# A change to a kernel

A Trainium2 kernel in raw Bass. Each change is traced through the code before it is run; then its result is given, and at the end why.

## The inputs

From the reference program:

~~~python
kernel_name = 'mk_seq_preln_d1_jaxref_r8_8492e7'
~~~

The reference program's inputs, by name, type and shape:

~~~text
L0_attn_x: float32 [2, 1024, 128]
L0_attn_h_filter: float32 [4, 128]
L0_attn_g_filter: float32 [4, 128]
L0_attn_h_synth: float32 [4, 128]
L0_attn_g_synth: float32 [4, 128]
L0_attn_norm_gamma: float32 [128]
L0_attn_norm_beta: float32 [128]
L0_ffn_gate_w: float32 [16, 128]
L0_ffn_up_w: float32 [16, 512, 128]
L0_ffn_up_b: float32 [16, 512]
L0_ffn_gw: float32 [16, 512, 128]
L0_ffn_gb: float32 [16, 512]
L0_ffn_down_w: float32 [16, 128, 512]
L0_ffn_down_b: float32 [16, 128]
L0_ffn_sh_gate_w: float32 [256, 128]
L0_ffn_sh_up_w: float32 [256, 128]
L0_ffn_sh_down_w: float32 [128, 256]
~~~

## The kernel

This version passes the check below. Parts that the changes do not touch are left out, as marked.

~~~python
from contextlib import ExitStack
import concourse.bass as bass
from concourse import mybir
ALU = mybir.AluOpType
ACT = mybir.ActivationFunctionType
AX = mybir.AxisListType
F32 = mybir.dt.float32
F16 = mybir.dt.float16
BF16 = mybir.dt.bfloat16
I32 = mybir.dt.int32
U32 = mybir.dt.uint32
U16 = mybir.dt.uint16
P = 128
LN_EPS = 1e-5
ATTN_EPS = 1e-6
HEAD = 8
def wavelet_attention_moe(nc, x, packed, weights, shared, down_b, out):
    NB, SEQ, C = x.shape
    TOK = NB * SEQ
    E, _, KINDS, FT, _ = weights.shape
    SHT = shared.shape[1] // KINDS
    CAP = -(-TOK * 2 // E)
    BLK = TOK // 256
    BPB = BLK // NB
    NT = TOK // P
    N1, N2 = SEQ // 2, SEQ // 4
    ROW = C + E
    GBUF = 7
    CH = CAP // P
    BITS = 30
    AHEAD = 13
    BETWEEN = (2, 2, 2, 2, 2, 2, 1, 1, 1, 1, 1, 1, 1, 0, 0, 0)
    LOW = 14
    HI = 16
    h_rows = nc.dram_tensor("h_rows", [TOK, ROW], F32)
    ctx = ExitStack()
    with ctx:
        ctx.enter_context(nc.allow_low_precision(reason="exact integers"))
        def sb(name, shape, dt=F32):
            return ctx.enter_context(nc.sbuf_tensor(name, shape, dt))
        def sem(name):
            return ctx.enter_context(nc.semaphore(name))
        bank = [ctx.enter_context(nc.psum_tensor(f"bank{i}", [P, 512], F32)) for i in range(8)]
        ident = sb("ident", [P, P])
        same8 = sb("same8", [P, P])
        same8_bf = sb("same8_bf", [P, P], BF16)
        earlier = sb("earlier", [P, P], BF16)
        pick = sb("pick", [P, 8])
        sel_lo = sb("sel_lo", [HI, P])
        token_no = sb("token_no", [P, 2 * P], F16)
        ident_h = sb("ident_h", [P, P], F16)
        digit = sb("digit", [P, HI, 8], F16)
        half_pow = sb("half_pow", [P, NT])
        consts = sb("consts", [P, packed.shape[1]])
# ... lines 55 to 64 left out
        sh_wT = sb("sh_wT", [P, 6, P])
# ... lines 66 to 70 left out
        x1 = sb("x1", [P, NT, C])
# ... lines 72 to 75 left out
        at = [0]
        def carve(n, base=None):
            if base is not None:
                at[0] = base
            a = area[:, at[0]:at[0] + n]
            at[0] += n
            return a
        xn_tok = carve(2048, 0).rearrange("p (i c) -> p i c", i=NT)
        xp = carve(4 * 514).rearrange("p (r b n) -> p r b n", r=2, b=NB)
        l1p = carve(2 * 516).rearrange("p (b n) -> p b n", b=NB)
        h1p = carve(2 * 514).rearrange("p (b n) -> p b n", b=NB)
        r1p = carve(2 * 514).rearrange("p (b n) -> p b n", b=NB)
        h2p = carve(2 * 258).rearrange("p (b n) -> p b n", b=NB)
        ap_ = carve(2 * 258).rearrange("p (b n) -> p b n", b=NB)
        one_hi = carve(2048, 0).bitcast(F16).rearrange("p (n a e) -> p n a e", a=HI, e=8)
        one_lo = carve(2048).bitcast(F16).rearrange("p (n b e) -> p n b e", b=HI, e=8)
        sel = carve(5 * 256).rearrange("p (k n) -> p k n", k=5)
        key = carve(3 * 128).bitcast(U16).rearrange("p (k n) -> p k n", k=3)
        bits = carve(512).bitcast(I32).rearrange("p (k n) -> p k n", k=2)
        carve(128)
        slot_i = carve(3 * 256).bitcast(I32).rearrange("p (k n) -> p k n", k=3)
        slot_h = carve(256).bitcast(F16).rearrange("p (k n) -> p k n", k=2)
        ext = carve(256)
        score2 = carve(256)
        slot_f = score2.bitcast(F16).rearrange("p (k n) -> p k n", k=2)
        xselT = carve(2 * CAP, 4104).rearrange("p (s n) -> p s n", s=2)
        hidden = carve(2 * FT * CAP).rearrange("p (s j n) -> p s j n", s=2, j=FT)
        eo = carve(2 * CH * C).rearrange("p (s c d) -> p s c d", s=2, c=CH)
        flat_hT = hT[:, :, :].rearrange("p i t -> p (i t)")
        flat_hrow = hrow[:, :, :].rearrange("p i t -> p (i t)")
# ... lines 106 to 108 left out
        vT = flat_hrow[:, 512:512 + 4 * 132].rearrange("p (k c) -> p k c", k=4)
        down_b_bc = x_tok
        junk = sb("junk", [P, 3, 256], BF16)
        sgate = sb("sgate", [P, 2, 512])
        SGB = 1024 // CAP
        sgate_e = sgate[:, :, :].rearrange("p t n -> p (t n)").rearrange("p (s n) -> p s n", n=CAP)
        UP_BANKS = [bank[i] for i in (0, 1, 2, 6, 7)]
        def up_bank(q):
            return UP_BANKS[q % len(UP_BANKS)]
        stats = sb("stats", [P, NT, 6])
        mean_var = sb("mean_var", [P, NT, 2])
        var_eps = sb("var_eps", [P, NT])
        rstd = sb("rstd", [P, NT])
        sum_var = sb("sum_var", [P, NT])
        shift = sb("shift", [P, NT])
        cnt = sb("cnt", [P, 8], BF16)
        neg_half8 = sb("neg_half8", [P, P], BF16)
        below = sb("below", [P, 256], BF16)
        search = sb("search", [P, 16])
        sh_hid = sb("sh_hid", [P, 2, 2, 512])
        sh_up = sb("sh_up", [P, 2, 512])
        sh_down = sb("sh_down", [P, 512])
        diag_c = sh_hid[:, :, :, :].rearrange("p s t n -> p (s t n)")[:, 0:10 * P].rearrange("p (k c) -> p k c", k=10)
        squares = sh_down[:, :].rearrange("p (t c) -> p t c", t=4)
        itab = sb("itab", [P, 32])
        itabT = sb("itabT", [HI, 256])
        rows = sb("rows", [P, 2, CH, 8], U32)
        s_x = [sem(f"s_x{h}") for h in range(2 * NB)]
# ... lines 137 to 203 left out
        s_shsil = sem("s_shsil")
        s_shhid = sem("s_shhid")
        s_shout = sem("s_shout")
        s_base = sem("s_base")
        s_store = sem("s_store")
        s_lasthid = sem("s_lasthid")
        s_lastbase = sem("s_lastbase")
        s_pos = sem("s_pos")
        s_posT = sem("s_posT")
        s_hot = sem("s_hot")
        s_tab = sem("s_tab")
        s_itab = sem("s_itab")
        s_itT = sem("s_itT")
        s_itTe = sem("s_itTe")
        s_spread = sem("s_spread")
        s_rows = sem("s_rows")
        s_gath = [sem(f"s_gath{i}") for i in range(GBUF)]
        s_xsT = sem("s_xsT")
        s_xs = sem("s_xs")
# ... lines 223 to 229 left out
        s_dve = sem("s_dve")
# ... lines 231 to 235 left out
        PHASE = ((1, 0), (0, 1), (1, 1), (0, 2))
        TAPS = (((0, 0), (1, 1), (2, 2)), ((3, 1), (4, 2)))
        def tap_sum(f, k):
            return (taps[:, 8 + 4 * f:9 + 4 * f], comb[:, f, 2:3], taps[:, 11 + 4 * f:12 + 4 * f],
                    comb[:, f, 0:1], comb[:, f, 1:2])[k]
        NORMS = [("x", 0), ("x", 1), ("x1", 0), ("x1", 1), ("x1", 2), ("x1", 3)]
        def norm_no(kind, g):
            return NORMS.index((kind, g)) + 1
        def norm_tiles_of(n):
            kind, g = NORMS[n - 1]
            return tiles(g) if kind == "x" else group(g)
        LAST = NT // 4 - 1
        def group(g):
            return slice(4 * g, 4 * g + 4)
        def psum_t(i):
            return bank[i // 4][:, (i % 4) * P:(i % 4 + 1) * P]
        def tiles(b):
            return slice(b * NT // NB, (b + 1) * NT // NB)
        ROUNDS = [b for b in range(BITS - LOW - 2, -1, -2)] + [b for b in range(LOW - 2, -1, -2)]
        PERIOD = 5
        EVEN_BANK = (bank[4], bank[7])
        ROUNDS_HIGH = (BITS - LOW) // 2
        def keys_of(r):
            return key[:, 0 if r < ROUNDS_HIGH else 2, :]
        block = ctx.enter_context(nc.Block())
        @block.sync
        def _(sp):
            def load_x(h):
                sp.dma_start(x_tok[:, 4 * h:4 * h + 4, :].rearrange("p (k r) c -> p k (r c)", r=2),
                             x_v[:, 2 * h:2 * h + 2, :]).then_inc(s_x[h], 16)
            load_x(0)
            load_x(1)
            sp.dma_start(consts[:, :], packed).then_inc(s_const, 16)
            load_x(2)
            load_x(3)
            sp.wait_ge(s_x[3], 16)
            sp.dma_start(sh_wT[:, :, :], shared).then_inc(s_shw, 16)
            for e in range(E):
                sp.dma_start(wT[:, e, :, :, :], weights[e]).then_inc(s_wT[e], 16)
            for b in range(NB):
                sp.wait_ge(s_hna, 1 + b)
                sp.wait_ge(s_hnv, 1 + b)
                sp.wait_ge(s_hrow, 1)
                sp.dma_start(h_v[:, b * BPB:(b + 1) * BPB, :],
                             hrow[:, tiles(b), :].rearrange("p (k r) c -> p k (r c)", r=2)).then_inc(s_hstore, 16)
            sp.dma_start(down_b_bc[:, :, :].rearrange("p e c -> p (e c)"),
                         down_b.rearrange("e c -> (e c)").partition_broadcast(P)).then_inc(s_db_in, 16)
            for n in range(NT // 4):
                if n < LAST:
                    sp.wait_ge(s_base, n + 1)
                else:
                    sp.wait_ge(s_lastbase, 1)
                sp.dma_start(out_v[:, 2 * n:2 * n + 2, :],
                             x1[:, 4 * n:4 * n + 4, :].rearrange("p (k r) c -> p k (r c)", r=2)).then_inc(s_store, 16)
            sp.wait_ge(s_hstore, 16 * NB)
            sp.wait_ge(s_store, 16 * (NT // 4))
            sp.wait_ge(s_scat, 16 * CH * E)
        @block.gpsimd
        def _(pool):
            step = [0]
            def link(ins):
                step[0] += 1
                ins.then_inc(s_pool, 1)
                pool.wait_ge(s_pool, step[0])
            link(pool.memset(ident[:, :], 0.0))
            pool.affine_select(out=ident[:, :], in_=ident[:, :], compare_op=ALU.not_equal, fill=1.0, base=0,
                               pattern=[[-1, P]], channel_multiplier=1).then_inc(s_ident, 1)
            pool.memset(half_pow[:, :], -0.5)
            pool.memset(xp[:, :, :, 0:1], 0.0)
# ... lines 305 to 312 left out
            link(pool.memset(same8[:, :], 1.0))
            link(pool.affine_select(out=same8[:, :], in_=same8[:, :], compare_op=ALU.is_ge, fill=0.0, base=0,
                                    pattern=[[-8, 16], [0, 8]], channel_multiplier=1))
            link(pool.affine_select(out=same8[:, :], in_=same8[:, :], compare_op=ALU.is_ge, fill=0.0, base=7,
                                    pattern=[[8, 16], [0, 8]], channel_multiplier=-1))
            pool.tensor_copy(ident_h[:, :], ident[:, :])
            pool.tensor_copy(same8_bf[:, :], same8[:, :])
            pool.tensor_scalar(neg_half8[:, :], same8[:, :], -0.5, 0.0, ALU.mult, ALU.add)
            pool.memset(cnt[:, 4:6], 0.0)
            pool.memset(cnt[:, 6:7], float(P))
            pool.affine_select(out=earlier[:, :], in_=same8[:, :], compare_op=ALU.is_ge, fill=0.0, base=-1,
                               pattern=[[1, P]], channel_multiplier=-1)
            link(pool.memset(sel_lo[:, :], 1.0))
            link(pool.affine_select(out=sel_lo[:, :], in_=sel_lo[:, :], compare_op=ALU.is_ge, fill=0.0, base=0,
                                    pattern=[[1, P]], channel_multiplier=-8))
            link(pool.affine_select(out=sel_lo[:, :], in_=sel_lo[:, :], compare_op=ALU.is_ge, fill=0.0, base=7,
                                    pattern=[[-1, P]], channel_multiplier=8))
            pool.iota(digit[:, :, :], pattern=[[1, HI], [0, 8]], base=0, channel_multiplier=0,
                      allow_small_or_imprecise_dtypes=True)
            pool.iota(token_no[:, :], pattern=[[1, 2], [256, BLK], [0, E]], base=0, channel_multiplier=2,
                      allow_small_or_imprecise_dtypes=True).then_inc(s_masks, 1)
            def norm_scale(n):
                w = norm_tiles_of(n)
                pool.wait_ge(s_stats, n)
                pool.tensor_tensor(rstd[:, w], var_eps[:, w], half_pow[:, w], ALU.pow).then_inc(s_rstd, 1)
            def sum_scale(g):
                pool.wait_ge(s_sq, g + 1)
                link(pool.tensor_scalar(sum_var[:, group(g)], sum_var[:, group(g)], 1.0, LN_EPS, ALU.mult, ALU.add))
                pool.tensor_tensor(sum_var[:, group(g)], sum_var[:, group(g)], half_pow[:, group(g)],
                                   ALU.pow).then_inc(s_sumrstd, 1)
            norm_scale(norm_no("x", 0))
            norm_scale(norm_no("x", 1))
            sum_scale(0)
            sum_scale(1)
            norm_scale(norm_no("x1", 0))
            sum_scale(2)
            norm_scale(norm_no("x1", 1))
            sum_scale(3)
            norm_scale(norm_no("x1", 2))
            norm_scale(norm_no("x1", 3))
            def shared_add(n):
                pool.wait_ge(s_shdn, n + 1)
                for k in range(4):
                    x1_k = x1[:, 4 * n + k, :]
                    last = pool.tensor_tensor(x1_k, sh_down[:, k * P:(k + 1) * P], x1_k, ALU.add)
                last.then_inc(s_base, 1)
            for n in range(LAST):
                for t in range(SHT):
                    pool.wait_ge(s_shsil, SHT * n + t + 1)
                    pool.wait_ge(s_shupe, SHT * n + t + 1)
                    if n >= 2:
                        pool.wait_ge(s_shout, n - 1)
                    for k in range(0, 512, P):
                        last = pool.tensor_tensor(sh_hid[:, n % 2, t, k:k + P], sh_up[:, t, k:k + P], sgate[:, t, k:k + P],
                                                  ALU.mult)
                    last.then_inc(s_shhid, 1)
                if n:
                    shared_add(n - 1)
            shared_add(LAST - 1)
            def gather(e, c):
                g, k = divmod(e, 8)
                if e % 8 == 0 and c == 0:
                    pool.wait_ge(s_rows, g + 1)
                if e >= GBUF and c == 0:
                    pool.wait_ge(s_eo, CH * (e - GBUF + 1))
                pool.indirect_dma_start(out=gath[:, e % GBUF, c, :], out_offset=None, in_=h_rows[:, :],
                                        in_offset=bass.IndirectOffsetOnAxis(ap=rows[:, g, c, k:k + 1], axis=0),
                                        ).then_inc(s_gath[e % GBUF], 16)
            def scatter(e):
                g, k = divmod(e, 8)
                if e == 0:
                    pool.wait_ge(s_store, 16 * (NT // 4))
                else:
                    pool.wait_ge(s_scat, 16 * CH * e)
                for c in range(CH):
                    pool.wait_ge(s_eo, CH * e + c + 1)
                    pool.indirect_dma_start(out=out_rows, in_=eo[:, e % 2, c, :], in_offset=None,
                                            out_offset=bass.IndirectOffsetOnAxis(ap=rows[:, g, c, k:k + 1], axis=0),
                                            compute_op=ALU.add).then_inc(s_scat, 16)
# ... lines 392 to 400 left out
        def weigh(act, e):
            act.wait_ge(s_eb, e + 1)
            for c in range(CH):
                act.activation(eo[:, e % 2, c, :], eo[:, e % 2, c, :], ACT.Copy,
                               scale=gath[:, e % GBUF, c, C + e:C + e + 1]).then_inc(s_eo, 1)
        @block.scalar
        def _(act):
            def diagonals(dst, src, scales):
                for k, scale in enumerate(scales):
                    last = act.activation(dst[:, k, :], src, ACT.Copy, scale=scale)
                last.then_inc(s_diag, 1)
            def norm_tiles(those, dst, src):
                for i in those:
                    last = act.activation(dst(i), src(i), ACT.Identity, bias=shift[:, i:i + 1],
                                          scale=rstd[:, i:i + 1])
                return last
            def norm_x(b):
                act.wait_ge(s_shift, b + 1)
                norm_tiles(range(8 * b + 1, 8 * b + 8, 2), lambda i: xn_tok[:, i, :],
                           lambda i: x_tok[:, i, :]).then_inc(s_xna, 1)
            def keep_xp(b, r):
                act.wait_ge(s_xnT, 2 * b + r + 1)
                act.copy(xp[:, r, b, 1:N1 + 1], bank[2 * b + r][:, :]).then_inc(s_xp, 1)
            act.wait_ge(s_ident, 1)
            act.wait_ge(s_const, 16)
            diagonals(diag[:, 0:4, :], ident[:, :], [taps[:, 4 + k:5 + k] for k in range(4)])
            act.wait_ge(s_gcp, 1)
            act.copy(gate_cT[:, :], bank[6][:, 0:E]).then_inc(s_gc, 1)
            norm_x(0)
            act.wait_ge(s_pad, 1)
# ... lines 431 to 438 left out
            act.wait_ge(s_h1, 1)
            act.copy(h1p[:, 0, 1:N1 + 1], bank[4][:, :]).then_inc(s_h1a, 1)
            diagonals(diag[:, 9:14, :], ident[:, :], [tap_sum(1, k) for k in range(5)])
            diagonals(diag[:, 4:9, :], ident[:, :], [tap_sum(0, k) for k in range(5)])
            act.wait_ge(s_l2, 1)
            act.activation(expf[:, :], l2f[:, :], ACT.Exp).then_inc(s_exp, 1)
            act.wait_ge(s_qvT, 1)
            act.copy(vT[:, :, 0:C], bank[6][:, :].rearrange("p (k c) -> p k c", k=4)).then_inc(s_vT, 1)
            act.wait_ge(s_qvT, 2)
            act.copy(kT[:, :], bank[7][:, :]).then_inc(s_kT, 1)
            diagonals(diag_c[:, 0:5, :], centre[:, :], [tap_sum(0, k) for k in range(5)])
            act.wait_ge(s_attnT, 2)
            act.copy(ap_[:, 1, 1:N2 + 1], bank[7][:, 0:N2]).then_inc(s_apa, 1)
            def keep_odd(b):
                act.wait_ge(s_up2, b + 1)
                act.copy(r1p[:, b, 2:N1 + 2:2], bank[5 + b][:, 0:N2]).then_inc(s_r1a, 1)
            keep_odd(0)
            def square_sum(g):
                act.wait_ge(s_up1, g + 1)
                if g:
                    act.wait_ge(s_sq, g)
                for i in range(4 * g, 4 * g + 4):
                    last = act.activation(squares[:, i % 4, :], psum_t(i), ACT.Square, scale=C ** -0.5, accum_out=sum_var[:, i:i + 1])
                last.then_inc(s_sq, 1)
            def features(those):
                act.wait_ge(s_shift, norm_no("x1", those[0] // 4))
                return norm_tiles(those, lambda i: hrow[:, i, 0:C], lambda i: x1[:, i, :])
            def keep_x1T(g):
                act.wait_ge(s_x1Tp, g + 1)
                act.copy(x1T[:, g % 2, :], bank[6 + g % 2][:, :]).then_inc(s_x1T, 1)
            def keep_hT(g):
                act.wait_ge(s_hTp, g + 1)
                act.copy(hT[:, group(g), :].rearrange("p i t -> p (i t)"), bank[6 + g % 2][:, :]).then_inc(s_hT, 1)
            square_sum(0)
            keep_odd(1)
# ... lines 474 to 486 left out
            keep_hT(0)
            def keep_down(n):
                act.wait_ge(s_shout, n + 1)
                if n:
                    act.wait_ge(s_base, n)
                act.copy(sh_down[:, :], bank[4][:, :]).then_inc(s_shdn, 1)
            def count_third(r):
                act.wait_ge(s_cand, r + 1)
                act.activation(below[:, :], keys_of(r), ACT.Sign, bias=search[:, 4:5], scale=-1.0,
                               accum_out=cnt[:, 2:3]).then_inc(s_cnta, 1)
            def keep_shared(n, part):
                t, kind = divmod(part, 2)
                if kind:
                    act.wait_ge(s_shu, SHT * n + t + 1)
                    act.copy(sh_up[:, t, :], bank[2 + t][:, :]).then_inc(s_shupe, 1)
                    return
                if n:
                    act.wait_ge(s_shhid, SHT * (n - 1) + t + 1)
                act.wait_ge(s_shg, SHT * n + t + 1)
                act.activation(sgate[:, t, :], bank[t][:, :], ACT.Silu).then_inc(s_shsil, 1)
            def keep_part(r):
                n, part = divmod(r, PERIOD)
                if part < 4:
                    keep_shared(n, part)
                elif n:
                    keep_down(n - 1)
            for r in range(len(ROUNDS)):
                count_third(r)
                if r:
# ... lines 516 to 518 left out
                if r == PERIOD:
                    features((4 * LAST, 4 * LAST + 1))
                if r == PERIOD + 1:
                    features((4 * LAST + 2,))
                if r == PERIOD + 2:
                    features((4 * LAST + 3,)).then_inc(s_hna, 1)
                if r in (8, 12):
                    keep_hT(r // 4)
            keep_part(len(ROUNDS) - 1)
            keep_down(LAST - 1)
            for part in (0, 2):
                keep_shared(LAST, part)
            for q in range(E * FT):
                e, j = divmod(q, FT)
                act.wait_ge(s_gu, q + 1)
                if q >= SGB:
                    act.wait_ge(s_hid, q - SGB + 1)
                act.activation(sgate_e[:, q % SGB, :], up_bank(q)[:, CAP:2 * CAP], ACT.Silu,
                               bias=biasT[:, 1, j, e:e + 1]).then_inc(s_sil, 1)
# ... lines 538 to 541 left out
        def _(dve):
            step = [0]
            def link(ins):
                step[0] += 1
                ins.then_inc(s_dve, 1)
                dve.wait_ge(s_dve, step[0])
            def row_stats(n, src):
                w = norm_tiles_of(n)
                for i in range(w.start, w.stop):
                    if n <= NB and i % 4 == 0:
                        dve.wait_ge(s_x[i // 4], 16)
                    last = dve.bn_stats(stats[:, i, :], src(i))
                link(last)
                for i in range(w.start, w.stop):
                    last = dve.bn_aggr(mean_var[:, i, :], stats[:, i, :])
                link(last)
                dve.tensor_scalar(var_eps[:, w], mean_var[:, w, 1], LN_EPS, None, ALU.add).then_inc(s_stats, 1)
            def norm_shift(n):
                w = norm_tiles_of(n)
                dve.wait_ge(s_rstd, n)
                dve.scalar_tensor_tensor(shift[:, w], mean_var[:, w, 0], -1.0, rstd[:, w], ALU.mult, ALU.mult).then_inc(s_shift, 1)
            def norm_tiles(those, dst, src):
                for i in those:
                    last = dve.tensor_scalar(dst(i), src(i), rstd[:, i:i + 1], shift[:, i:i + 1], ALU.mult, ALU.add)
                return last
            dve.wait_ge(s_ident, 1)
            dve.tensor_reduce(pick[:, :], ident[:, :].rearrange("p (a e) -> p e a", e=8), AX.X, ALU.add)
            dve.tensor_scalar(centre[:, :], ident[:, :], -1.0 / C, None, ALU.add).then_inc(s_centre, 1)
            tok = lambda i: x_tok[:, i, :]
            row_stats(1, tok)
# ... lines 572 to 594 left out
            def level2(dst, t0, k):
                src = l1p[:, :, k:k + N1:2]
                if k == 0:
                    return dve.tensor_scalar(dst, src, taps[:, t0:t0 + 1], None, ALU.mult)
                return dve.scalar_tensor_tensor(dst, src, taps[:, t0 + k:t0 + k + 1], dst, ALU.mult, ALU.add)
            def add_beta(g):
                dve.tensor_tensor(x_tok[:, group(g), :], x_tok[:, group(g), :],
                                  beta_bc.unsqueeze(1).to_broadcast([P, 4, C]), ALU.add)
            def high1(k):
                r, o = PHASE[k]
                dst, src = h1p[:, 1, 1:N1 + 1], xp[:, r, 1, o:o + N1]
                if k == 0:
                    return dve.tensor_scalar(dst, src, taps[:, 4:5], None, ALU.mult)
                return dve.scalar_tensor_tensor(dst, src, taps[:, 4 + k:5 + k], dst, ALU.mult, ALU.add)
# ... lines 609 to 626 left out
            dve.tensor_tensor(kvz[:, :, 0:C], kv[:, :, 0:C],
                              same8[:, :].unsqueeze(1).to_broadcast([P, NB, P]), ALU.mult).then_inc(s_kvm, 1)
            link(high1(1))
            link(high1(2))
# ... lines 631 to 635 left out
            for b in range(NB):
                dve.tensor_tensor(attn_tok[:, b, :, :].rearrange("p t (h d) -> p t h d", d=HEAD),
                                  nd[b][:, :, 0:C].rearrange("p t (h d) -> p t h d", d=HEAD),
                                  rden[:, b, :, :].unsqueeze(3).to_broadcast([P, N2 // P, C // HEAD, HEAD]),
                                  ALU.mult).then_inc(s_attn, 1)
            high1(3).then_inc(s_h1v, 1)
            dve.wait_ge(s_xna, NB)
# ... lines 643 to 657 left out
            def x1_t(i):
                return x1[:, i, :]
            def block_out(g):
                dve.wait_ge(s_sumrstd, g + 1)
                for i in range(4 * g, 4 * g + 4):
                    last = dve.scalar_tensor_tensor(x1[:, i, :], psum_t(i), sum_var[:, i:i + 1], gamma_bc, ALU.mult, ALU.mult)
                link(last)
                dve.tensor_tensor(x1[:, group(g), :], x1[:, group(g), :], x_tok[:, group(g), :], ALU.add).then_inc(s_x1b, 1)
            def stats_of_x1(g):
                dve.wait_ge(s_x1b, g + 1)
                row_stats(norm_no("x1", g), x1_t)
            add_beta(2)
            add_beta(3)
            def features(g):
                dve.wait_ge(s_shift, norm_no("x1", g))
                norm_tiles(range(4 * g, 4 * g + 4), lambda i: hrow[:, i, 0:C], x1_t).then_inc(s_hnv, 1)
            for g in range(LAST + 1):
# ... lines 675 to 681 left out
            features(2)
            dve.wait_ge(s_rstd, norm_no("x1", LAST))
            dve.wait_ge(s_logit, 1)
            dve.tensor_tensor(logits[:, :].rearrange("p (r e k) -> p r e k", r=2, e=E),
                              bank[4][:, 0:256].rearrange("p (r e k) -> p r e k", r=2, e=E),
                              rstd[:, :].rearrange("p (k r) -> p r k", r=2).unsqueeze(2).to_broadcast([P, 2, E, BLK]),
                              ALU.mult).then_inc(s_scaled, 1)
            norm_shift(norm_no("x1", LAST))
            dve.wait_ge(s_score, 1)
# ... lines 691 to 701 left out
            def raise_thr(bit):
                return dve.scalar_tensor_tensor(thr, reached, float(1 << bit), thr, ALU.mult, ALU.add)
# ... lines 704 to 740 left out
            gt, eq, scan_gt, scan_eq = (sel[:, k, :] for k in range(4))
            slot_gt, slot_eq = slot_f[:, 0, :], slot_f[:, 1, :]
            dve.tensor_scalar(gt, both, found, 0.0, ALU.is_gt, ALU.add, accum_out=cnt[:, 0:1])
            dve.tensor_scalar(eq, both, found, 0.0, ALU.is_equal, ALU.add,
                              accum_out=cnt[:, 1:2]).then_inc(s_cnt, 1)
            dve.wait_ge(s_cnt, len(ROUNDS) + 1)
            dve.tensor_tensor_scan(scan_gt, gt, gt, 0.0, ALU.add, ALU.max)
            link(dve.tensor_tensor_scan(scan_eq, eq, eq, 0.0, ALU.add, ALU.max))
            dve.wait_ge(s_tot, len(ROUNDS) + 1)
            dve.scalar_tensor_tensor(slot_gt, scan_gt, bank[5][:, 510:511], gt, ALU.add, ALU.mult)
            dve.scalar_tensor_tensor(slot_eq, scan_eq, bank[5][:, 511:512], eq, ALU.add, ALU.mult).then_inc(s_pos, 1)
            dve.wait_ge(s_posT, 1)
            link(dve.tensor_scalar(slot_i[:, 0, :].rearrange("p (r k e) -> p r k e", r=2, k=BLK),
                                   bank[5][:, 0:256].rearrange("p (r e k) -> p r k e", r=2, k=BLK),
                                   -1.0, None, ALU.add))
            dve.tensor_scalar(slot_i[:, 1, :], slot_i[:, 0, :], 4, None, ALU.arith_shift_right)
            link(dve.tensor_scalar(slot_i[:, 2, :], slot_i[:, 0, :], HI - 1, None, ALU.bitwise_and))
            link(dve.tensor_copy(slot_h[:, :, :], slot_i[:, 1:3, :]))
            def one_hot(dst, k, g):
                part = slot_h[:, k, :].rearrange("p (n e) -> p n e", e=8)[:, g::2, :]
                return dve.tensor_tensor(dst[:, g::2, :, :], part.unsqueeze(2).to_broadcast([P, NT, HI, 8]),
                                         digit[:, :, :].unsqueeze(1).to_broadcast([P, NT, HI, 8]), ALU.is_equal)
            def times_token(g):
                lo = one_lo[:, g::2, :, :]
                tok_g = token_no[:, :].rearrange("p (n e) -> p n e", e=8)[:, g::2, :]
                return dve.tensor_tensor(lo, lo, tok_g.unsqueeze(2).to_broadcast([P, NT, HI, 8]), ALU.mult)
            def own_expert(g):
                dve.wait_ge(s_tab, g + 1)
                link(dve.tensor_tensor(ext[:, 0:P].rearrange("p (b e) -> p b e", e=8),
                                       bank[6 + g][:, 0:P].rearrange("p (b e) -> p b e", e=8),
                                       pick[:, :].unsqueeze(1).to_broadcast([P, HI, 8]), ALU.mult))
                dve.tensor_reduce(itab[:, g * HI:(g + 1) * HI], ext[:, 0:P].rearrange("p (b e) -> p b e", e=8), AX.X,
                                  ALU.add).then_inc(s_itab, 1)
            def keep_table(g):
                dve.wait_ge(s_itT, g + 1)
                dve.tensor_copy(itabT[:, g * P:(g + 1) * P], bank[5][0:HI, 0:P]).then_inc(s_itTe, 1)
            def slot_rows(g):
                dve.wait_ge(s_spread, g + 1)
                link(dve.tensor_tensor(ext[:, P:2 * P].rearrange("p (g e a) -> p g e a", g=CH, e=8),
                                       bank[5][:, P:2 * P].rearrange("p (g a e) -> p g e a", g=CH, e=8),
                                       pick[:, :].unsqueeze(1).unsqueeze(1).to_broadcast([P, CH, 8, 8]), ALU.mult))
                dve.tensor_reduce(rows[:, g, :, :].rearrange("p c e -> p (c e)"),
                                  ext[:, P:2 * P].rearrange("p (m a) -> p m a", a=8), AX.X, ALU.add).then_inc(s_rows, 1)
            link(one_hot(one_lo, 1, 0))
            times_token(0)
            one_hot(one_hi, 0, 0).then_inc(s_hot, 1)
            link(one_hot(one_lo, 1, 1))
            own_expert(0)
            times_token(1)
            keep_table(0)
            one_hot(one_hi, 0, 1).then_inc(s_hot, 1)
            slot_rows(0)
            for t in range(SHT):
                dve.wait_ge(s_shsil, SHT * LAST + t + 1)
                dve.wait_ge(s_shu, SHT * LAST + t + 1)
                dve.tensor_tensor(sh_hid[:, LAST % 2, t, :], bank[2 + t][:, :], sgate[:, t, :], ALU.mult).then_inc(s_lasthid, 1)
            own_expert(1)
            keep_table(1)
            slot_rows(1)
            def keep_x(e):
                dve.wait_ge(s_xsT, e + 1)
                if e >= 2:
                    dve.wait_ge(s_gu, FT * (e - 1))
                dve.tensor_copy(xselT[:, e % 2, :], bank[5][:, 0:CAP]).then_inc(s_xs, 1)
            def add_bias(e):
                dve.wait_ge(s_dn, e + 1)
                if e >= 2:
                    dve.wait_ge(s_scat, 16 * CH * (e - 1))
                dve.tensor_tensor(eo[:, e % 2, :, :], bank[3 + e % 2][:, 0:CAP].rearrange("p (c d) -> p c d", c=CH),
                                  down_b_bc[:, e, :].unsqueeze(1).to_broadcast([P, CH, C]), ALU.add).then_inc(s_eb, 1)
            dve.wait_ge(s_shout, LAST + 1)
            last_x1 = x1[:, group(LAST), :].rearrange("p i c -> p (i c)")
            dve.wait_ge(s_base, LAST)
            dve.tensor_tensor(last_x1, bank[4][:, :], last_x1, ALU.add).then_inc(s_lastbase, 1)
            dve.wait_ge(s_db_in, 16)
            keep_x(0)
            for q in range(E * FT):
                e, j = divmod(q, FT)
                dve.wait_ge(s_sil, q + 1)
                if e >= 2:
                    dve.wait_ge(s_dn, e - 1)
                dve.scalar_tensor_tensor(hidden[:, e % 2, j, :], up_bank(q)[:, 0:CAP], biasT[:, 0, j, e:e + 1],
                                         sgate_e[:, q % SGB, :], ALU.add, ALU.mult).then_inc(s_hid, 1)
                if j == 1 and e > 0:
                    add_bias(e - 1)
# ... lines 826 to 829 left out
        def _(pe):
            pe.wait_ge(s_ident, 1)
            def stay_warm(n, spare):
                for _ in range(n):
                    pe.matmul(spare[:, 0:P], ident[:, :], ident[:, :], start=True, stop=True)
# ... lines 835 to 838 left out
            def turn_xn(b, r):
                pe.wait_ge((s_xnv, s_xna)[r], b + 1)
                for k in range(BPB):
                    last = pe.transpose(bank[2 * b + r][:, k * P:(k + 1) * P], xn_tok[:, 2 * (b * BPB + k) + r, :],
                                        ident[:, :])
                last.then_inc(s_xnT, 1)
            def analyse_high(k):
                r, o = PHASE[k]
                return pe.matmul(bank[4][:, :], diag[:, k, :], xp[:, r, 0, o:o + N1], start=(k == 0), stop=(k == 3))
# ... lines 848 to 857 left out
            def place(n, t):
                blk, par = divmod(4 * n + t, 2)
                return blk // BPB, par, (blk % BPB) * P, bank[n][:, t * P:(t + 1) * P]
            def add_xn(n):
                pe.wait_ge(s_xp, 2 * (n // 2) + 2)
                for t in range(4):
                    b, par, m0, dst = place(n, t)
                    pe.matmul(dst, xp[:, par, b, m0 + 1:m0 + 1 + P], ident[:, :], start=(t == 0), stop=False,
                              is_transpose=True, skip_group_check=True)
            def synth(n, those, band, d0):
                for t in those:
                    b, par, m0, dst = place(n, t)
                    for k, o in TAPS[par]:
                        last = pe.matmul(dst, band[:, b, m0 + o:m0 + o + P], diag_c[:, d0 - 4 + k, :], start=False,
                                         stop=(d0 == 4 and o == 2), skip_group_check=True)
                return last
            def synth2_high(n, those=range(4)):
                pe.wait_ge((s_h1a, s_h1v)[n // 2], 1)
                pe.wait_ge(s_diag, 2)
                synth(n, those, h1p, 9)
            def synth2_low(n):
                pe.wait_ge(s_diag, 5)
                pe.wait_ge(s_r1v, n // 2 + 1)
                pe.wait_ge(s_r1a, n // 2 + 1)
                synth(n, range(4), r1p, 4).then_inc(s_up1, 1)
            def synth1_even(b):
                for k, o in TAPS[0]:
                    last = pe.matmul(EVEN_BANK[b][:, 0:N2], diag[:, 9 + k, :], h2p[:, b, o:o + N2], start=(k == 0),
                                     stop=(o == 2))
                last.then_inc(s_up2h, 1)
            def synth1_odd(b, band, d0):
                for k, o in TAPS[1]:
                    last = pe.matmul(bank[5 + b][:, 0:N2], diag[:, d0 + k, :], band[:, b, o:o + N2],
                                     start=(d0 == 9 and k == 3), stop=(d0 == 4 and o == 2), skip_group_check=True)
                return last
# ... lines 893 to 941 left out
            def turn_x1(n):
                pe.wait_ge(s_x1b, n + 1)
                if n >= 2:
                    pe.wait_ge(s_x1T, n - 1)
                for t in range(4):
                    last = pe.transpose(bank[6 + n % 2][:, t * P:(t + 1) * P], x1[:, 4 * n + t, :], ident[:, :])
                last.then_inc(s_x1Tp, 1)
# ... lines 949 to 953 left out
            def features_T(n):
                pe.wait_ge(s_hna, 1)
                if n == 0:
                    pe.wait_ge(s_x1T, LAST + 1)
                if n in (1, 2):
                    pe.wait_ge(s_hnv, n)
# ... lines 960 to 966 left out
            def router(n):
                pe.wait_ge(s_x1T, n + 1)
                for t in range(4):
                    blk, par = divmod(4 * n + t, 2)
                    o = par * P + blk
                    last = pe.matmul(bank[4][:, o:par * P + P:BLK], x1T[:, n % 2, t * P:(t + 1) * P], gate_cT[:, :],
                                     start=True, stop=True)
                return last
            WARM_T = (0, 8, 8, 0)
            WARM_1 = 2
            WARM_I, WARM_E, WARM_S, WARM_L, WARM_C = 0, 0, 6, 3, 10
# ... lines 978 to 991 left out
            def count(n):
                pe.wait_ge(s_cand, n)
                pe.matmul(bank[5][:, 509:512], same8_bf[:, :], cnt[:, 4:7], start=True, stop=False, skip_group_check=True)
                pe.wait_ge(s_cnta, n)
                pe.matmul(bank[5][:, 511:512], neg_half8[:, :], cnt[:, 2:3], start=False, stop=False, skip_group_check=True)
                pe.wait_ge(s_cnt, n)
                pe.matmul(bank[5][:, 509:511], same8_bf[:, :], cnt[:, 0:2], start=False, stop=True,
                          skip_group_check=True).then_inc(s_tot, 1)
            def shared_up(n, t, kind):
                if n:
                    pe.wait_ge((s_shsil, s_shupe)[kind], SHT * (n - 1) + t + 1)
                pe.wait_ge(s_hT, n + 1)
                rhs = hT[:, 4 * n:4 * n + 4, :].rearrange("p i t -> p (i t)")
                pe.matmul(bank[2 * kind + t][:, :], sh_wT[:, 2 * kind + t, :], rhs, start=True,
                          stop=True).then_inc((s_shg, s_shu)[kind], 1)
            def shared_down(n, t):
                if n < LAST:
                    pe.wait_ge(s_shhid, SHT * (n + 1))
                else:
                    pe.wait_ge(s_lasthid, SHT)
                if n:
                    pe.wait_ge(s_shdn, n)
                for k in range(SHT):
                    last = pe.matmul(bank[4][:, t * P:(t + 1) * P], sh_hid[:, n % 2, k, t * P:(t + 1) * P], sh_wT[:, 4 + k, :],
                                     start=(k == 0), stop=(k == SHT - 1))
                if t == 3:
                    last.then_inc(s_shout, 1)
            stay_warm(WARM_C, bank[7])
            pe.wait_ge(s_shw, 16)
            pe.wait_ge(s_score, 1)
            for r in range(len(ROUNDS)):
                count(r + 1)
                n, part = divmod(r, PERIOD)
                if n < LAST and part < 4:
                    shared_up(n, part // 2, part % 2)
                    if n:
# ... lines 1028 to 1030 left out
                if r in (1, 7, 11):
                    features_T(1 + r // 4)
            pe.wait_ge(s_cnt, len(ROUNDS) + 1)
            pe.matmul(bank[5][:, 510:511], earlier[:, :], cnt[:, 0:1], start=True, stop=True)
            pe.matmul(bank[5][:, 511:512], same8_bf[:, :], cnt[:, 0:1], start=True, stop=False)
            pe.matmul(bank[5][:, 511:512], earlier[:, :], cnt[:, 1:2], start=False, stop=True).then_inc(s_tot, 1)
            for t in range(4):
                shared_down(LAST - 1, t)
            pe.wait_ge(s_pos, 1)
            for r in range(2):
                for k in range(2):
                    last = pe.matmul(bank[5][:, r * P:(r + 1) * P], slot_f[:, k, r:256:2], ident_h[:, :], start=(k == 0),
                                     stop=(k == 1))
            last.then_inc(s_posT, 1)
            for t in range(4):
                shared_up(LAST, t // 2, t % 2)
            stay_warm(WARM_I, bank[6])
            def table(g):
                pe.wait_ge(s_hot, g + 1)
                for i in range(NT):
                    n = 2 * i + g
                    last = pe.matmul(bank[6 + g][:, 0:P], one_hi[:, n, :, :].rearrange("p a e -> p (a e)"),
                                     one_lo[:, n, :, :].rearrange("p b e -> p (b e)"), start=(i == 0), stop=(i == NT - 1))
                last.then_inc(s_tab, 1)
            def turn_table(g):
                pe.wait_ge(s_itab, g + 1)
                pe.transpose(bank[5][0:HI, 0:P], itab[:, g * HI:(g + 1) * HI], ident[:, :]).then_inc(s_itT, 1)
            def spread(g):
                pe.wait_ge(s_itTe, g + 1)
                pe.matmul(bank[5][:, P:2 * P], sel_lo[:, :], itabT[:, g * P:(g + 1) * P], start=True,
                          stop=True).then_inc(s_spread, 1)
# ... lines 1062 to 1064 left out
            table(1)
            pe.wait_ge(s_shsil, SHT * (LAST + 1))
            stay_warm(WARM_1, bank[1])
            pe.wait_ge(s_rows, 1)
            turn_table(1)
            spread(1)
            def turn_x(e):
                pe.wait_ge(s_gath[e % GBUF], 16 * CH * (e // GBUF + 1))
                if e == 0:
                    pe.wait_ge(s_rows, 2)
                else:
                    pe.wait_ge(s_xs, e)
                for c in range(CH):
                    last = pe.transpose(bank[5][:, c * P:(c + 1) * P], gath[:, e % GBUF, c, 0:C], ident[:, :])
                last.then_inc(s_xsT, 1)
            LAG = 2
            def down(q):
                e, j = divmod(q, FT)
                pe.wait_ge(s_hid, q + 1)
                if q == FT:
                    pe.wait_ge(s_lastbase, 1)
                if j == 0 and e >= 2:
                    pe.wait_ge(s_eb, e - 1)
                for c in range(CH):
                    last = pe.matmul(bank[3 + e % 2][:, c * P:(c + 1) * P], hidden[:, e % 2, j, c * P:(c + 1) * P],
                                     wT[:, e, 2, j, :], start=(j == 0 and c == 0), stop=(j == FT - 1),
                                     skip_group_check=True)
                if j == FT - 1:
                    last.then_inc(s_dn, 1)
            for t in range(4):
                shared_down(LAST, t)
            turn_x(0)
            for q in range(E * FT):
                e, j = divmod(q, FT)
                if j == 0:
                    pe.wait_ge(s_wT[e], 16)
                    pe.wait_ge(s_xs, e + 1)
                if q >= len(UP_BANKS):
                    pe.wait_ge(s_hid, q - len(UP_BANKS) + 1)
                pe.matmul(up_bank(q)[:, 0:CAP], wT[:, e, 0, j, :], xselT[:, e % 2, :], start=True, stop=True)
                pe.matmul(up_bank(q)[:, CAP:2 * CAP], wT[:, e, 1, j, :], xselT[:, e % 2, :], start=True,
                          stop=True).then_inc(s_gu, 1)
                if q >= LAG:
                    down(q - LAG)
                if j == 2 and e + 1 < E:
                    turn_x(e + 1)
            for q in range(E * FT - LAG, E * FT):
                down(q)
_OUTS = [((2, 1024, 128), 'float32')]
def _laid_out(inputs):
# ... lines 1115 to 1118 left out
    E, F, D = ffn("up_w").shape
# ... lines 1120 to 1132 left out
def kernel(**inputs):
# ... lines 1134 to 1139 left out
    for name, a in _laid_out(inputs).items():
        arrays[f"in_{name}_dram"] = a
        args.append(nc.dram_tensor(f"in_{name}_dram", a.shape, _mybir.dt.from_np(a.dtype), kind="ExternalInput").ap())
    for i, (shape, dtype) in enumerate(_OUTS):
        dt = _mybir.dt.from_np(_np.dtype(dtype))
        args.append(nc.dram_tensor(f"out_{i}_dram", shape, dt, kind="ExternalOutput").ap())
# ... lines 1146 to 1149 left out
~~~

## The check

Each version is built for the chip and then run in the instruction-level simulator with its race detector on. The run must end, and the outputs must be finite and agree with the reference within bounds. A version can fail by a data race, a semaphore race, a deadlock, NaN or inf, wrong values, a read of memory that it has not written, or a refusal by the build. The simulator fills memory that was never written with NaN and refuses most reads of bytes that still belong to an earlier tile.

## Change 1, to the kernel above

~~~diff
--- before.py
+++ after.py
@@ -32,6 +32,7 @@
     BETWEEN = (2, 2, 2, 2, 2, 2, 1, 1, 1, 1, 1, 1, 1, 0, 0, 0)
     LOW = 14
     HI = 16
+    ROUND16 = 1.5 * 2 ** 27
     h_rows = nc.dram_tensor("h_rows", [TOK, ROW], F32)
     ctx = ExitStack()
     with ctx:
@@ -93,7 +94,9 @@
         key = carve(3 * 128).bitcast(U16).rearrange("p (k n) -> p k n", k=3)
         bits = carve(512).bitcast(I32).rearrange("p (k n) -> p k n", k=2)
         carve(128)
-        slot_i = carve(3 * 256).bitcast(I32).rearrange("p (k n) -> p k n", k=3)
+        slot_y = carve(256)
+        slot_s = carve(256)
+        carve(256)
         slot_h = carve(256).bitcast(F16).rearrange("p (k n) -> p k n", k=2)
         ext = carve(256)
         score2 = carve(256)
@@ -115,6 +118,9 @@
         UP_BANKS = [bank[i] for i in (0, 1, 2, 6, 7)]
         def up_bank(q):
             return UP_BANKS[q % len(UP_BANKS)]
+        slots = [bank[i][:, 0:256].rearrange("p (r e k) -> p r k e", r=2, k=BLK) for i in (5, 6)]
+        def by_token(v):
+            return v[:, :].rearrange("p (r k e) -> p r k e", r=2, k=BLK)
         stats = sb("stats", [P, NT, 6])
         mean_var = sb("mean_var", [P, NT, 2])
         var_eps = sb("var_eps", [P, NT])
@@ -210,6 +216,7 @@
         s_lastbase = sem("s_lastbase")
         s_pos = sem("s_pos")
         s_posT = sem("s_posT")
+        s_slots = sem("s_slots")
         s_hot = sem("s_hot")
         s_tab = sem("s_tab")
         s_itab = sem("s_itab")
@@ -281,10 +288,10 @@
             sp.dma_start(down_b_bc[:, :, :].rearrange("p e c -> p (e c)"),
                          down_b.rearrange("e c -> (e c)").partition_broadcast(P)).then_inc(s_db_in, 16)
             for n in range(NT // 4):
-                if n < LAST:
+                if n < LAST - 1:
                     sp.wait_ge(s_base, n + 1)
                 else:
-                    sp.wait_ge(s_lastbase, 1)
+                    sp.wait_ge(s_lastbase, n - LAST + 2)
                 sp.dma_start(out_v[:, 2 * n:2 * n + 2, :],
                              x1[:, 4 * n:4 * n + 4, :].rearrange("p (k r) c -> p k (r c)", r=2)).then_inc(s_store, 16)
             sp.wait_ge(s_hstore, 16 * NB)
@@ -327,7 +334,7 @@
                                     pattern=[[1, P]], channel_multiplier=-8))
             link(pool.affine_select(out=sel_lo[:, :], in_=sel_lo[:, :], compare_op=ALU.is_ge, fill=0.0, base=7,
                                     pattern=[[-1, P]], channel_multiplier=8))
-            pool.iota(digit[:, :, :], pattern=[[1, HI], [0, 8]], base=0, channel_multiplier=0,
+            pool.iota(digit[:, :, :], pattern=[[-1, HI], [0, 8]], base=-1, channel_multiplier=0,
                       allow_small_or_imprecise_dtypes=True)
             pool.iota(token_no[:, :], pattern=[[1, 2], [256, BLK], [0, E]], base=0, channel_multiplier=2,
                       allow_small_or_imprecise_dtypes=True).then_inc(s_masks, 1)
@@ -368,7 +375,8 @@
                     last.then_inc(s_shhid, 1)
                 if n:
                     shared_add(n - 1)
-            shared_add(LAST - 1)
+            pool.wait_ge(s_itTe, 1)
+            pool.memset(cnt[:, 7:8], 0.0)
             def gather(e, c):
                 g, k = divmod(e, 8)
                 if e % 8 == 0 and c == 0:
@@ -525,7 +533,8 @@
                 if r in (8, 12):
                     keep_hT(r // 4)
             keep_part(len(ROUNDS) - 1)
-            keep_down(LAST - 1)
+            act.wait_ge(s_posT, 2)
+            act.copy(by_token(slot_s), slots[1]).then_inc(s_slots, 1)
             for part in (0, 2):
                 keep_shared(LAST, part)
             for q in range(E * FT):
@@ -750,12 +759,10 @@
             dve.scalar_tensor_tensor(slot_gt, scan_gt, bank[5][:, 510:511], gt, ALU.add, ALU.mult)
             dve.scalar_tensor_tensor(slot_eq, scan_eq, bank[5][:, 511:512], eq, ALU.add, ALU.mult).then_inc(s_pos, 1)
             dve.wait_ge(s_posT, 1)
-            link(dve.tensor_scalar(slot_i[:, 0, :].rearrange("p (r k e) -> p r k e", r=2, k=BLK),
-                                   bank[5][:, 0:256].rearrange("p (r e k) -> p r k e", r=2, k=BLK),
-                                   -1.0, None, ALU.add))
-            dve.tensor_scalar(slot_i[:, 1, :], slot_i[:, 0, :], 4, None, ALU.arith_shift_right)
-            link(dve.tensor_scalar(slot_i[:, 2, :], slot_i[:, 0, :], HI - 1, None, ALU.bitwise_and))
-            link(dve.tensor_copy(slot_h[:, :, :], slot_i[:, 1:3, :]))
+            link(dve.tensor_scalar(by_token(slot_y), slots[0], -(HI + 1) / 2, ROUND16, ALU.add, ALU.add))
+            dve.wait_ge(s_slots, 1)
+            link(dve.scalar_tensor_tensor(slot_h[:, 1, :], slot_y[:, :], ROUND16, slot_s[:, :], ALU.subtract,
+                                          ALU.subtract))
             def one_hot(dst, k, g):
                 part = slot_h[:, k, :].rearrange("p (n e) -> p n e", e=8)[:, g::2, :]
                 return dve.tensor_tensor(dst[:, g::2, :, :], part.unsqueeze(2).to_broadcast([P, NT, HI, 8]),
@@ -781,15 +788,21 @@
                                        pick[:, :].unsqueeze(1).unsqueeze(1).to_broadcast([P, CH, 8, 8]), ALU.mult))
                 dve.tensor_reduce(rows[:, g, :, :].rearrange("p c e -> p (c e)"),
                                   ext[:, P:2 * P].rearrange("p (m a) -> p m a", a=8), AX.X, ALU.add).then_inc(s_rows, 1)
+            def add_shared(n, src):
+                x1_n = x1[:, group(n), :].rearrange("p i c -> p (i c)")
+                dve.wait_ge(s_shout, n + 1)
+                dve.tensor_tensor(x1_n, src[:, :], x1_n, ALU.add).then_inc(s_lastbase, 1)
+            dve.tensor_scalar(slot_h[:, 0, :], slot_y[:, :], HI - ROUND16, -1.0 / HI, ALU.add, ALU.mult)
             link(one_hot(one_lo, 1, 0))
             times_token(0)
             one_hot(one_hi, 0, 0).then_inc(s_hot, 1)
             link(one_hot(one_lo, 1, 1))
             own_expert(0)
+            keep_table(0)
+            slot_rows(0)
             times_token(1)
-            keep_table(0)
             one_hot(one_hi, 0, 1).then_inc(s_hot, 1)
-            slot_rows(0)
+            add_shared(LAST - 1, bank[4])
             for t in range(SHT):
                 dve.wait_ge(s_shsil, SHT * LAST + t + 1)
                 dve.wait_ge(s_shu, SHT * LAST + t + 1)
@@ -808,10 +821,7 @@
                     dve.wait_ge(s_scat, 16 * CH * (e - 1))
                 dve.tensor_tensor(eo[:, e % 2, :, :], bank[3 + e % 2][:, 0:CAP].rearrange("p (c d) -> p c d", c=CH),
                                   down_b_bc[:, e, :].unsqueeze(1).to_broadcast([P, CH, C]), ALU.add).then_inc(s_eb, 1)
-            dve.wait_ge(s_shout, LAST + 1)
-            last_x1 = x1[:, group(LAST), :].rearrange("p i c -> p (i c)")
-            dve.wait_ge(s_base, LAST)
-            dve.tensor_tensor(last_x1, bank[4][:, :], last_x1, ALU.add).then_inc(s_lastbase, 1)
+            add_shared(LAST, bank[7])
             dve.wait_ge(s_db_in, 16)
             keep_x(0)
             for q in range(E * FT):
@@ -1009,10 +1019,10 @@
                     pe.wait_ge(s_shhid, SHT * (n + 1))
                 else:
                     pe.wait_ge(s_lasthid, SHT)
-                if n:
+                if 0 < n < LAST:
                     pe.wait_ge(s_shdn, n)
                 for k in range(SHT):
-                    last = pe.matmul(bank[4][:, t * P:(t + 1) * P], sh_hid[:, n % 2, k, t * P:(t + 1) * P], sh_wT[:, 4 + k, :],
+                    last = pe.matmul(bank[7 if n == LAST else 4][:, t * P:(t + 1) * P], sh_hid[:, n % 2, k, t * P:(t + 1) * P], sh_wT[:, 4 + k, :],
                                      start=(k == 0), stop=(k == SHT - 1))
                 if t == 3:
                     last.then_inc(s_shout, 1)
@@ -1037,11 +1047,12 @@
             for t in range(4):
                 shared_down(LAST - 1, t)
             pe.wait_ge(s_pos, 1)
-            for r in range(2):
-                for k in range(2):
-                    last = pe.matmul(bank[5][:, r * P:(r + 1) * P], slot_f[:, k, r:256:2], ident_h[:, :], start=(k == 0),
-                                     stop=(k == 1))
-            last.then_inc(s_posT, 1)
+            for i in (5, 6):
+                for r in range(2):
+                    for k in range(2):
+                        last = pe.matmul(bank[i][:, r * P:(r + 1) * P], slot_f[:, k, r:256:2], ident_h[:, :],
+                                         start=(k == 0), stop=(k == 1))
+                last.then_inc(s_posT, 1)
             for t in range(4):
                 shared_up(LAST, t // 2, t % 2)
             stay_warm(WARM_I, bank[6])
@@ -1081,8 +1092,6 @@
             def down(q):
                 e, j = divmod(q, FT)
                 pe.wait_ge(s_hid, q + 1)
-                if q == FT:
-                    pe.wait_ge(s_lastbase, 1)
                 if j == 0 and e >= 2:
                     pe.wait_ge(s_eb, e - 1)
                 for c in range(CH):
@@ -1099,6 +1108,8 @@
                 if j == 0:
                     pe.wait_ge(s_wT[e], 16)
                     pe.wait_ge(s_xs, e + 1)
+                if q == len(UP_BANKS) - 1:
+                    pe.wait_ge(s_lastbase, 2)
                 if q >= len(UP_BANKS):
                     pe.wait_ge(s_hid, q - len(UP_BANKS) + 1)
                 pe.matmul(up_bank(q)[:, 0:CAP], wT[:, e, 0, j, :], xselT[:, e % 2, :], start=True, stop=True)
~~~

### Trace

1. Hunks in order.
- ROUND16 = 1.5·2^27 is added.
- slot_i (768 words) becomes slot_y, slot_s and a spare 256; later offsets in area are unchanged.
- slots: views of bank[5] and bank[6] columns 0:256; helper by_token.
- New semaphore s_slots.
- SP: the store of group 2 waits on s_lastbase ≥ 1, group 3 on ≥ 2.
- Pool: digit becomes −1..−16.
- Pool: shared_add(2) is removed; a wait on s_itTe ≥ 1 and a memset of cnt[:, 7:8] are added.
- ACT: keep_down(2) is removed; a copy bank[6] → slot_s is added.
- DVE: the integer digit split becomes a float split.
- DVE: add_shared is added, slot_h[0] is written, and the order changes.
- DVE: the last add reads bank[7].
- PE: shared_down(3) writes bank[7], without the s_shdn wait.
- PE: the slot matmuls write banks 5 and 6, so s_posT reaches 2.
- PE: the s_lastbase wait moves from down to q == 4, with value 2.

2. Sizes. TOK = 2048, NT = 16, LAST = 3, BLK = 8. The 256-wide logits view with r = 2, k = 8 gives E = 16, CAP = 256, CH = 2; six slices of sh_wT give SHT = 2.

3. Arithmetic. s is the PSUM value, slot + 1, or 0 when unselected. Floats in [2^27, 2^28) are spaced 16 apart, so y − ROUND16 is s − 8.5 rounded to a multiple of 16, never a tie.
- s = 1: −7.5 → 0. lo = 0 − 1 = −1; hi = (0 + 16)·(−1/16) = −1. Both match digit 0.
- s = 16: 7.5 → 0. lo = −16, digit 15; hi digit 0.
- s = 17: 8.5 → 16. lo = −1; hi = −2, digit 1.
- s = 256: 247.5 → 240. lo = −16, hi = −16.
- s = 0: −8.5 → −16. lo = −16, hi = −0, which matches no digit, so the product vanishes.
- s > 256: hi ≤ −17, no match.
`HI - ROUND16` is a multiple of 16 below 2^28 and exact in fp32. All results are exact in F16, and the encoding agrees with the old one.

4. DVE neighbours. slot_y is written under link before both readers. slot_h[1] is written under link, then `tensor_scalar(slot_h[:, 0, :]...)` carries no link. Can one_hot(one_hi, 0, 0) read it stale? `link(one_hot(one_lo, 1, 0))` lies between, and that wait is on a later instruction of the same FIFO queue. times_token(1) follows the link on one_hot(one_lo, 1, 1). The scalar_tensor_tensor has two SBUF inputs, both from partition 0; the tensor_scalar has one PSUM input. All legal.

5. Bank 5 after the slot matmuls. DVE reads slots[0] after s_posT ≥ 1, incremented on the last bank[5] matmul. PE then works on bank[6] and banks 0–3. The next bank[5] write, turn_table(0), needs s_itab, which DVE raises later. No overlap.

6. Bank 6, earlier users. The new matmuls write bank[6][:, 0:256]. keep_hT(2) reads bank[6] on ACT. Is that read finished? shared_up(2, …) waits `s_hT ≥ 3`, and PE runs it for r = 10..13, before the slot matmuls. keep_hT(3) reads bank[7]. The order holds through s_hT.

7. Bank 6, later users. ACT reads it after s_posT ≥ 2. `stay_warm(WARM_I, bank[6])` has WARM_I = 0 and emits nothing. table(0) waits on s_hot ≥ 1, which DVE raises after `dve.wait_ge(s_slots, 1)`, so the copy is complete first. Lines 1062–1064 are left out; table(0), turn_table(0) and spread(0) are not printed at their call.

8. slot_s. Offsets: one_hi and one_lo 0..4096, sel to 5376, key to 5760, bits to 6272, spare to 6400; slot_y 6400, slot_s 6656..6912. ACT is now the writer there. The early views end at 2048 + 2056 + 1032 + 1028 + 1028 + 516 + 516 = 8224, so r1p (6164..7192) overlapped it; its PE readers precede the matmuls behind s_posT ≥ 2. hidden later covers it, written by DVE after its own read. Closed.

9. ACT order and deadlock. ACT waits on s_posT ≥ 2, which needs s_pos and shared_down(2): s_shhid ≥ 6 and s_shdn ≥ 2. With 15 rounds (8 + 7), keep_part(14) gives n = 2, part = 4, so keep_down(1) runs before the new wait and s_shdn reaches 2. It needs s_base ≥ 1, from shared_add(0). No cycle. The removed keep_down(2) carried s_shout ≥ 3 and s_base ≥ 2, guarding only its own copy from bank[4] into sh_down, which is gone. s_shdn ≥ 3 has no remaining waiter: shared_add(2) is gone and `0 < n < LAST` excludes n = 3.

10. Pool. The wait on s_itTe ≥ 1 needs keep_table(0), which needs no further Pool work; shared_add(1) precedes it. cnt[:, 7:8] is read by no printed line (reads cover 0:3 and 4:7), and a 2-byte SBUF memset is legal.

11. Reordered DVE against PE. DVE: own_expert(0), keep_table(0), slot_rows(0), then s_hot = 2. slot_rows(0) needs spread(0) before `table(1)` blocks on s_hot ≥ 2. The printed lines after table(1) hold only turn_table(1) and spread(1), so the g = 0 calls come before it. No cycle.

12. Bank 4. add_shared(2) reads it after s_shout ≥ 3. Group 2 of x1 had its earlier readers on PE (turn_x1) and on DVE, the last of them in features(2); ACT's features of group 3 precede s_slots. The next bank[4] write is down for e = 1, issued at q = FT + 2, after q = 4 with its s_lastbase ≥ 2 wait whenever FT ≥ 2; independently it waits on s_hid, which DVE raises after both adds. Ordered.

13. Bank 7. table(1) writes it and own_expert(1) reads it. shared_down(3) writes it after `turn_table(1)`, which waits on s_itab ≥ 2, raised by the reduce that follows the linked read. Safe. Each t block opens with start at k = 0 and closes before the next. add_shared(3) waits on s_shout ≥ 4. up_bank(4) is bank[7], and `pe.wait_ge(s_lastbase, 2)` stands before it. DVE raises that before keep_x(0), without needing anything from q ≥ 4.

14. s_lastbase. Both increments come from DVE in FIFO order. SP waits: n = 0, 1 on s_base 1, 2; n = 2 on 2 − 3 + 2 = 1; n = 3 on 2. Each value has one meeting increment. s_posT likewise comes from in-order matmuls.

15. Weighing. No fault follows from the printed lines. The riskiest new access is the PE write of bank[7] in shared_down(3), closed by `pe.wait_ge(s_itab, g + 1)` in turn_table(1); next is ACT's bank[6] read, closed by s_slots ahead of s_hot. The residual risk is a race through left-out lines. The forecast is a pass.

Verdict before the run: it passes the check (chance of passing: 80 in 100).

### Result

The version passed the check. It also gave the right result on a Trainium2 chip.

## Why change 1 passed

A near version failed with a data race:

~~~text
PsumBankConflict: PSUM bank conflict (core 0): Activation READ(bank5) and the earlier DVE READ(bank5) both use PSUM bank 5, partitions 0-31, and nothing orders them: the earlier instruction is DVE instruction #272 and engine Activation is only synchronized with DVE instructions through #271.
[cut]
~~~

From that version to this one:

~~~diff
--- before.py
+++ after.py
@@ -119,5 +119,5 @@
         def up_bank(q):
             return UP_BANKS[q % len(UP_BANKS)]
-        slots = bank[5][:, 0:256].rearrange("p (r e k) -> p r k e", r=2, k=BLK)
+        slots = [bank[i][:, 0:256].rearrange("p (r e k) -> p r k e", r=2, k=BLK) for i in (5, 6)]
         def by_token(v):
             return v[:, :].rearrange("p (r k e) -> p r k e", r=2, k=BLK)
@@ -534,6 +534,6 @@
                     keep_hT(r // 4)
             keep_part(len(ROUNDS) - 1)
-            act.wait_ge(s_posT, 1)
-            act.copy(by_token(slot_s), slots).then_inc(s_slots, 1)
+            act.wait_ge(s_posT, 2)
+            act.copy(by_token(slot_s), slots[1]).then_inc(s_slots, 1)
             for part in (0, 2):
                 keep_shared(LAST, part)
@@ -760,5 +760,5 @@
             dve.scalar_tensor_tensor(slot_eq, scan_eq, bank[5][:, 511:512], eq, ALU.add, ALU.mult).then_inc(s_pos, 1)
             dve.wait_ge(s_posT, 1)
-            link(dve.tensor_scalar(by_token(slot_y), slots, -(HI + 1) / 2, ROUND16, ALU.add, ALU.add))
+            link(dve.tensor_scalar(by_token(slot_y), slots[0], -(HI + 1) / 2, ROUND16, ALU.add, ALU.add))
             dve.wait_ge(s_slots, 1)
             link(dve.scalar_tensor_tensor(slot_h[:, 1, :], slot_y[:, :], ROUND16, slot_s[:, :], ALU.subtract,
@@ -1048,9 +1048,10 @@
                 shared_down(LAST - 1, t)
             pe.wait_ge(s_pos, 1)
-            for r in range(2):
-                for k in range(2):
-                    last = pe.matmul(bank[5][:, r * P:(r + 1) * P], slot_f[:, k, r:256:2], ident_h[:, :], start=(k == 0),
-                                     stop=(k == 1))
-            last.then_inc(s_posT, 1)
+            for i in (5, 6):
+                for r in range(2):
+                    for k in range(2):
+                        last = pe.matmul(bank[i][:, r * P:(r + 1) * P], slot_f[:, k, r:256:2], ident_h[:, :],
+                                         start=(k == 0), stop=(k == 1))
+                last.then_inc(s_posT, 1)
             for t in range(4):
                 shared_up(LAST, t // 2, t % 2)
~~~

The change gives the slot numbers in PSUM two readers, DVE's `tensor_scalar` into `slot_y` and ScalarE's copy into `slot_s`. In the near version `slots` was one view of `bank[5][:, 0:256]`, both engines waited on `s_posT` ≥ 1, and no wait stood between them. The message names that pair, an Activation read and a DVE read of bank 5. The rule is in the Trainium skill, page "PSUM — Partial Sum Buffer": two engines on one bank and quadrant at once collide, reads against reads included. Message and page agree.

This version gives each reader its own bank. `for i in (5, 6):` computes the product twice, DVE reads `slots[0]` after `s_posT` ≥ 1, and ScalarE reads `slots[1]` after `act.wait_ge(s_posT, 2)`, raised by the last `bank[6]` matmul. The original kernel printed only DVE's read there.

Bank 6 then needs its own order. The read in `keep_hT` is covered by `pe.wait_ge(s_hT, n + 1)` in `shared_up`. The write in `table` waits on `s_hot`, which DVE raises after `dve.wait_ge(s_slots, 1)`. Bank 7 is held by `pe.wait_ge(s_itab, g + 1)` and `pe.wait_ge(s_lastbase, 2)`. The simulator pass covers the checker; the chip run gave the right result separately.

The trace in hindsight. Steps 5 to 7 decided it, ordering banks 5 and 6, though the trace never stated that the second bank exists to keep two readers apart, and step 15 ranked bank 7 first. Step 5, "PE then works on bank[6] and banks 0–3", omits bank 4, which `shared_down` does not touch there, so it holds. Step 8 named only `hidden` as the later cover of `slot_s`, which depends on `FT`, a value the printed lines do not fix: with `FT` = 4, `hidden` ends at 4616 + 2048 = 6664 and `eo` covers the rest, but DVE's `add_bias` is its first writer, so the order holds. Steps 7 and 11 rested on the left-out calls for g = 0; step 6 read its banks from the printed `6 + g % 2`, which gives bank 6 for `keep_hT(2)` and bank 7 for `keep_hT(3)`, but its count of `s_hT` rests on a left-out `keep_hT(1)` call; step 2 inferred E and SHT. The pass settles the doubt in step 15 about a race through left-out lines.

To carry over. When a change adds a second engine as a reader of a PSUM result, check that the two reads fall in different banks or quadrants or that a semaphore orders them; a common wait on the producer orders neither against the other. If the result is duplicated into another bank, trace that bank's previous reader and next writer as well.
